# A change to a kernel

A Trainium2 kernel in raw Bass. Each change is traced through the code before it is run; then its result is given, and at the end why.

## The inputs

From the reference program:

~~~python
kernel_name = 'mk_adj_ffn_d1_adj_r2_b0a72b'
~~~

The reference program's inputs, by name, type and shape:

~~~text
x: float32 [64, 128, 256]
adj: float32 [64, 128, 128]
L0_gnn_Wv: float32 [256, 256]
L0_gnn_bv: float32 [256]
L0_gnn_aw: float32 [512, 1]
L0_gnn_ab: float32 [1]
L0_gnn_Wk: float32 [3, 256, 256]
L0_gnn_bk: float32 [3, 256]
L0_ffn_W_fc1: float32 [512, 256]
L0_ffn_b_fc1: float32 [512]
L0_ffn_W_in: float32 [2048, 512]
L0_ffn_conv_w: float32 [1024, 4]
L0_ffn_conv_b: float32 [1024]
L0_ffn_W_xproj: float32 [64, 1024]
L0_ffn_W_dt: float32 [1024, 32]
L0_ffn_b_dt: float32 [1024]
L0_ffn_A_log: float32 [1024, 16]
L0_ffn_D: float32 [1024]
L0_ffn_W_out: float32 [512, 1024]
L0_ffn_W_fc2: float32 [256, 512]
L0_ffn_b_fc2: float32 [256]
~~~

## The kernel

This version passes the check below. Parts that the changes do not touch are left out, as marked.

~~~python
from contextlib import ExitStack
import concourse.bass as bass
from concourse import mybir
F32 = mybir.dt.float32
ALU = mybir.AluOpType
ACT = mybir.ActivationFunctionType
BATCH, L, DIM = 64, 128, 256
P = 128
INNER = 1024
STATE = 16
RANK = 32
TAPS = 4
HID = 512
HOPS = 3
PAIR = 2
GROUPS = BATCH // PAIR
T = PAIR * L
KC = DIM // P
HC = HID // P
J = INNER // P
# ... lines 21 to 23 left out
JP = J // 2
U = JP * Q
# ... lines 26 to 33 left out
TURN = 10
U_STEPS = (0, 2, 4, 6)
Z_STEPS = (26, 27, 28, 29)
X_STEPS = (12, 13)
DT_STEPS = (15, 17, 19, 21)
EXP_STEPS = (19, 23)
LN_STEP = 25
SILU_U, SILU_Z = 10, 3
OUT_STEPS = {8: (0, 1, 2), 9: (3, 4, 5), 10: (6, 7)}
LAST_OUT = {20: (0, 1, 2, 3), 28: (4, 5)}
# ... lines 44 to 50 stand in the diff
ND = U - NP
def dve_before(v):
    return sum(1 for w in range(v) if w not in POOL_UNITS)
def pool_before(v):
    return sum(1 for w in POOL_UNITS if w < v)
# ... lines 56 to 62 stand in the diff
            return ctx.enter_context(nc.sbuf_tensor(name, shape, F32))
        def sem(name):
            return ctx.enter_context(nc.semaphore(name))
        wxz = sb("wxz", [P, KC, 2 * INNER])
        wo = sb("wo", [P, J, DIM])
        wx = sb("wx", [P, J, PROJ])
        rows = sb("rows", [P, INNER])
        wks = sb("wks", [P, HOPS, KC, DIM])
        wi_rep = sb("wi_rep", [P, KC, P])
        wj_rep = sb("wj_rep", [P, KC, P])
        ident = sb("ident", [P, P])
        decay = sb("decay", [P, J, STATE])
        bxz = sb("bxz", [P, 2 * J])
        chan = sb("chan", [P, TAPS + 3, J])
        bconv = sb("bconv", [P, J])
        edge = sb("edge", [P, J, TAPS - 1])
        part = sb("part", [P, TAPS - 1, J])
        c0 = sb("c0", [P, 2])
        halfs = sb("halfs", [P, PAIR])
        ones3 = rows[32:32 + HOPS, PAIR * DIM:PAIR * DIM + P]
        one1 = rows[64:65, PAIR * DIM:PAIR * DIM + P]
        wdt = rows[0:RANK, :]
        bk_row = rows[32:32 + HOPS, 0:PAIR * DIM]
        bo_row = rows[64:65, 0:PAIR * DIM]
        bc = sb("bc", [P, 2, 2, STATE, T])
        delta = sb("delta", [P, 2, J, T])
        relu = sb("relu", [P, J, T])
        u = sb("u", [P, 2, J, T])
        zs = sb("zs", [P, 2, J, T])
        xnT = sb("xnT", [P, 2, KC, T])
        st = sb("st", [P, SLOTS, SU, 2, T])
        du_sb = sb("du_sb", [P, 2, 2, T])
        diag = sb("diag", [P, J, P])
        dbc = sb("dbc", [PROJ, T])
        xg = sb("xg", [P, 2, PAIR, DIM])
        adjt = sb("adjt", [P, 2, PAIR, L])
        xn = sb("xn", [P, PAIR, DIM])
        xT = sb("xT", [P, KC, T])
        att = sb("att", [P, PAIR, L])
        x1k = sb("x1k", [P, PAIR, DIM])
        x2k = sb("x2k", [P, PAIR, DIM])
# ... lines 104 to 106 left out
        last_x = sb("last_x", [P, PAIR, DIM])
# ... lines 108 to 119 left out
        g0 = bank("g0", [P, 512])
        x_ps = d_ps[0:PROJ, 0, :]
        d_all = d_ps[:, :, :].rearrange("p j t -> p (j t)")
        y_all = y_ps[:, :, :].rearrange("p j t -> p (j t)")
        o_ps = g0[:, :].rearrange("p (b d) -> p b d", b=PAIR)
        f_ps = dec[:, 0, :, :, :].rearrange("p s j t -> p s (j t)")
# ... lines 126 to 133 left out
            return v
        s_winT = staged(HC, 2 * INNER).rearrange("p (c e) -> p c e", c=HC)
        s_fc1 = staged(HC, DIM).rearrange("p (c e) -> p c e", c=HC)
        s_wout = staged(HC, INNER).rearrange("p (c e) -> p c e", c=HC)
        s_fc2T = staged(HC, DIM).rearrange("p (c e) -> p c e", c=HC)
        s_wvT = staged(KC, DIM).rearrange("p (c e) -> p c e", c=KC)
        s_awrep = staged(2 * KC, P).rearrange("p (c e) -> p c e", c=2 * KC)
        s_aw = staged(2 * KC)
        s_bv = staged(KC)
        s_bvrep = staged(KC, P).rearrange("p (c e) -> p c e", c=KC)
# ... lines 144 to 150 stand in the diff
        u_mm z_mm u_biased z_biased taps silu_u silu_z proj_mm dbc_made bc_stored b_loaded c_loaded
        dt_mm abs_relu soft_exp soft_ln delta_made du_made du_copied
        decays injected p_injected scanned c_times summed y_gated out_mm finished out_stored"""
        S = {n: sem(n) for n in names.split()}
        def wait(eng, name, value):
            if isinstance(value, int) and value <= 0:
                return
            eng.wait_ge(S[name], value)
        def stand(eng):
            eng.sem_inc(S["stands"], 1)
# ... lines 161 to 172 left out
        def graph_steps(k, p, v, ends, begins):
            steps = []
            if ends and v < GRAPH_END:
                steps.append((k + 2, p, v + U - TURN))
            if begins and v >= TURN:
                steps.append((k + 3, 1 - p, v - TURN))
            return steps
        def has_previous(k):
            return not (isinstance(k, int) and k <= 0)
        block = ctx.enter_context(nc.Block())
        GRAPH_LOADS = [
# ... lines 184 to 191 stand in the diff
        ]
        FOLDS = KC * (2 * INNER // 512)
        @block.sync
        def _(sp):
            for dst, src in GRAPH_LOADS:
                sp.dma_start(dst, src).then_inc(S["w_graph"], 16)
            def body(sp, k, p, scan, dense, ends, begins):
                if not scan and not dense and not ends:
                    bias_columns(sp)
                g = k + 3
                if begins and not (isinstance(g, int) and g == 0):
                    wait(sp, "x1_stored", 16 * (g - 1))
                    stand(sp)
                    wait(sp, "normed", 2 * (g - 1))
                    stand(sp)
                    sp.dma_start(xg[:, 1 - p, :, :], x[bass.ds(g * PAIR, PAIR)].rearrange("b t d -> t b d")
                                 if not isinstance(g, int) else
                                 x[g * PAIR:(g + 1) * PAIR].rearrange("b t d -> t b d")).then_inc(S["x_loaded"], 16)
                    wait(sp, "alpha_made", g - 1)
                    stand(sp)
                    sp.dma_start(adjt[:, 1 - p, :, :], adjT[bass.ds(g * PAIR, PAIR)].rearrange("b j i -> j b i")
                                 if not isinstance(g, int) else
                                 adjT[g * PAIR:(g + 1) * PAIR].rearrange("b j i -> j b i")).then_inc(S["adj_loaded"], 16)
                if ends:
                    g = k + 2
                    wait(sp, "x1_made", g + 1)
                    stand(sp)
                    sp.dma_start(x1_dram[bass.ds(g, 1)].rearrange("a p n -> (a p) n")
                                 if not isinstance(g, int) else x1_dram[g],
                                 xg[:, p, :, :].rearrange("p b d -> p (b d)")).then_inc(S["x1_stored"], 16)
                if has_previous(k) and scan:
                    store_out(sp, k - 1)
                if scan:
                    wait(sp, "out_stored", 16 * k)
                    stand(sp)
# ... lines 227 to 232 stand in the diff
                    wait(sp, "dbc_made", g + 1)
                    stand(sp)
                    wait(sp, "b_loaded", 16 * g)
                    stand(sp)
                    sp.dma_start(bc_dram[r].rearrange("a (s t) -> (a s) t", s=STATE),
                                 dbc[RANK:PROJ, :]).then_inc(S["bc_stored"], 16)
                    wait(sp, "bc_stored", 16 * g + 16)
                    stand(sp)
                    wait(sp, "injected", ND * (g - 1))
                    stand(sp)
                    wait(sp, "p_injected", NP * (g - 1))
                    stand(sp)
                    if isinstance(g, int) and g == 1:
                        sp.wait_ge(S["wo_folded"], JP)
                    sp.dma_start(bc[:, r, 0, :, :].rearrange("p s t -> p (s t)"),
                                 bc_dram[r, 0:1].to_broadcast([P, STATE * T])).then_inc(S["b_loaded"], 16)
                    wait(sp, "c_times", U * (g - 1))
                    stand(sp)
                    sp.dma_start(bc[:, r, 1, :, :].rearrange("p s t -> p (s t)"),
                                 bc_dram[r, 1:2].to_broadcast([P, STATE * T])).then_inc(S["c_loaded"], 16)
# ... lines 253 to 262 stand in the diff
                stand(sp)
                sp.dma_start(out[bass.ds(g * PAIR, PAIR)].rearrange("b t d -> t b d")
                             if not isinstance(g, int) else
                             out[g * PAIR:(g + 1) * PAIR].rearrange("b t d -> t b d"),
                             last_x[:, :, :]).then_inc(S["out_stored"], 16)
            def tail(sp, k, p):
                store_out(sp, k - 1)
                sp.wait_ge(S["out_stored"], 16 * GROUPS)
                sp.wait_ge(S["x1_stored"], 16 * GROUPS)
# ... lines 272 to 274 left out
        def _(pool):
            def body(pool, k, p, scan, dense, ends, begins):
                r = 1 - p
                for v in range(U):
                    steps = graph_steps(k, p, v, ends, begins)
# ... lines 280 to 296 left out
                    if scan:
# ... lines 298 to 304 left out
                    if dense:
# ... lines 306 to 313 left out
            def sequence_starts(pool, g, r):
                wait(pool, "taps", CONV * (g + 1))
                first = u[:, r, :, :].rearrange("p j (b t) -> p j b t", b=PAIR)[:, :, :, 0:TAPS - 1]
                nc.gpsimd.tensor_tensor(first, first, edge[:, :, None, :].to_broadcast([P, J, PAIR, TAPS - 1]),
                                        ALU.add).then_inc(S["edged"], 1)
            def step_size(pool, g, r, i):
                if i == 0:
                    wait(pool, "soft_ln", g + 1)
                nc.gpsimd.tensor_tensor(delta[:, r, 2 * i:2 * i + 2, :], delta[:, r, 2 * i:2 * i + 2, :],
                                        relu[:, 2 * i:2 * i + 2, :], ALU.add).then_inc(S["delta_made"], 1)
            def step_input(pool, g, r, i):
                wait(pool, "delta_made", JP * g + i + 1)
                wait(pool, "du_copied", JP * g + i - 1)
                wait(pool, "p_injected", NP * g + pool_before(Q * (i - 1)) if i else NP * (g - 1) + pool_before(Q * (JP - 1)))
                nc.gpsimd.tensor_tensor(du_sb[:, i % 2, :, :], delta[:, r, 2 * i:2 * i + 2, :],
                                        u[:, r, 2 * i:2 * i + 2, :], ALU.mult).then_inc(S["du_made"], 1)
            def inject(pool, g, r, v):
# ... lines 331 to 333 left out
                wait(pool, "du_made", JP * g + i + 1)
# ... lines 335 to 337 left out
                                        ALU.mult).then_inc(S["p_injected"], 1)
            def c_product(pool, k, p, v):
                if v == 0:
                    wait(pool, "c_loaded", 16 * k + 16)
                wait(pool, "scanned", U * k + v + 1)
                q, sl = v % Q, v % SLOTS
                nc.gpsimd.tensor_tensor(st[:, sl, :, :, :], st[:, sl, :, :, :],
                                        bc[:, p, 1, SU * q:SU * q + SU, None, :].to_broadcast([P, SU, 2, T]),
                                        ALU.mult).then_inc(S["c_times"], 1)
# ... lines 347 to 352 stand in the diff
            nc.scalar.activation(wj_rep[:, :, :], g0[:, 0:KC * P].rearrange("p (c e) -> p c e", c=KC), ACT.Copy)
            nc.scalar.activation(wi_rep[:, :, :], g0[:, KC * P:2 * KC * P].rearrange("p (c e) -> p c e", c=KC),
                                 ACT.Copy)
            nc.scalar.activation(c0[:, 0:1], y_all[:, 0:1], ACT.Copy)
# ... lines 357 to 374 stand in the diff
                nc.scalar.activation(du[:, :, :], du_sb[:, i % 2, :, :], ACT.Copy).then_inc(S["du_copied"], 1)
            def decays(act, k, p, v):
                i, q = v // Q, v % Q
                if v == 0 and isinstance(k, int) and k == 0:
                    act.wait_ge(S["decay_neg"], 1)
                    act.wait_ge(S["dec_zeroed"], 1)
                if q == 0:
                    copy_du(act, k, p, i)
                    wait(act, "delta_made", JP * k + i + 1)
# ... lines 384 to 391 left out
            def body(act, k, p, scan, dense, ends, begins):
                r = 1 - p
                for v in range(U):
                    if dense and v - 1 in U_STEPS:
                        evacuate_u(act, k + 1, r, U_STEPS.index(v - 1))
                    if scan and v + 1 < U:
                        decays(act, k, p, v + 1)
                    if dense and v + 1 == U:
                        decays(act, k + 1, r, 0)
                    if dense:
                        dense_act(act, k + 1, r, v)
                    if scan and v == SILU_Z:
                        wait(act, "z_biased", J * k + J)
                        nc.scalar.activation(zs[:, p, :, :], zs[:, p, :, :], ACT.Silu).then_inc(S["silu_z"], 1)
                    if scan and v == FINISH_STEP and has_previous(k):
# ... lines 407 to 412 stand in the diff
                wait(act, "out_mm", k + 1)
                nc.scalar.activation(last_x[:, :, :], o_ps[:, :, :], ACT.Copy).then_inc(S["finished"], 1)
            def evacuate_u(act, g, r, i):
                wait(act, "u_mm", J // 2 * g + i + 1)
                wait(act, "summed", U * (g - 2) + Q * (i + 1))
                if isinstance(g, int) and g == 0 and i == 0:
                    act.wait_ge(S["bias_loaded"], 16)
                    act.wait_ge(S["bconv_made"], 1)
                for j in (2 * i, 2 * i + 1):
                    nc.scalar.activation(u[:, r, j, :], d_ps[:, j % 2, :], ACT.Identity, bias=bconv[:, j:j + 1],
                                         scale=chan[:, TAPS - 1, j:j + 1]).then_inc(S["u_biased"], 1)
            def dense_act(act, g, r, v):
                if v - 1 in Z_STEPS:
                    i = Z_STEPS.index(v - 1)
# ... lines 427 to 432 stand in the diff
                if v == SILU_U:
                    wait(act, "edged", g + 1)
                    nc.scalar.activation(u[:, r, :, :], u[:, r, :, :], ACT.Silu).then_inc(S["silu_u"], 1)
                if v - 1 == X_STEPS[1]:
                    wait(act, "proj_mm", g + 1)
                    wait(act, "bc_stored", 16 * g)
                    nc.scalar.activation(dbc[:, :], x_ps, ACT.Copy).then_inc(S["dbc_made"], 1)
# ... lines 440 to 445 stand in the diff
                        bias = chan[:, TAPS + 1, j:j + 1]
                        nc.scalar.activation(delta[:, r, j, :], d_ps[:, j % 2, :], ACT.Abs, bias=bias)
                        nc.scalar.activation(relu[:, j, :], d_ps[:, j % 2, :], ACT.Relu, bias=bias)\
                            .then_inc(S["abs_relu"], 1)
                if v in EXP_STEPS:
                    h = EXP_STEPS.index(v)
                    wait(act, "abs_relu", J * g + 4 * h + 4)
                    nc.scalar.activation(delta[:, r, 4 * h:4 * h + 4, :], delta[:, r, 4 * h:4 * h + 4, :],
                                         ACT.Exp, scale=-1.0).then_inc(S["soft_exp"], 1)
# ... lines 455 to 458 left out
            def graph_act(act, g, p, v):
# ... lines 460 to 469 left out
                if v == 8:
                    wait(act, "transposed", 2 * g + 1)
                    nc.scalar.activation(xT[:, :, :].rearrange("p c t -> p (c t)"), g0[:, :], ACT.Copy)\
                        .then_inc(S["xT_made"], 1)
                if v == 18:
                    wait(act, "x2k_mm", g + 1)
                    nc.scalar.activation(x2k[:, :, :].rearrange("p b d -> p (b d)"), g0[:, :], ACT.Copy)\
                        .then_inc(S["x2k_made"], 1)
                if v == 17:
                    wait(act, "rinv_made", g + 1)
                    for b in range(PAIR):
                        a = nc.scalar.activation(xn[:, b, 0:P], ident[:, :], ACT.Copy, scale=rinv[:, b:b + 1])
                    a.then_inc(S["rinv_diag"], 1)
                if v == 11:
                    wait(act, "e_mm", g + 1)
                    nc.scalar.activation(att[:, :, :].rearrange("p b i -> p (b i)"), g0[:, 0:T], ACT.Exp, bias=c0[:, 0:1])
                    nc.scalar.activation(g0[:, T:2 * T], g0[:, 0:T], ACT.Exp, bias=c0[:, 1:2], scale=0.2)\
                        .then_inc(S["e_exp"], 1)
                if v == 25:
                    wait(act, "x1k_mm", g + 1)
                    nc.scalar.activation(x1k[:, :, :].rearrange("p b d -> p (b d)"), g0[:, :], ACT.Copy)\
                        .then_inc(S["x1k_made"], 1)
                if v == 37:
                    wait(act, "transposed", 2 * g + 2)
                    wait(act, "z_mm", JP * (g - 1))
                    nc.scalar.activation(xnT[:, p, :, :].rearrange("p c t -> p (c t)"), g0[:, :], ACT.Copy)\
# ... lines 496 to 498 left out
        def _(pe):
            pe.wait_ge(S["w_graph"], 16 * len(GRAPH_LOADS))
            pe.wait_ge(S["reps_made"], 2)
            pe.wait_ge(S["memsets"], 1)
            for half in range(2):
                for c in range(KC):
                    for m in range(KC):
                        nc.tensor.matmul(g0[:, (half * KC + c) * P:(half * KC + c + 1) * P],
                                         s_wvT[:, m, c * P:(c + 1) * P], s_awrep[:, half * KC + m, :],
                                         start=(m == 0), stop=(m == KC - 1))
            for h in range(2 * KC):
                nc.tensor.matmul(y_all[:, 0:1], s_bvrep[:, h % KC, :], s_aw[:, h:h + 1],
                                 start=(h == 0), stop=False)
            nc.tensor.matmul(y_all[:, 0:1], one1, s_ab[64:65, :], start=False, stop=True).then_inc(S["attn_mm"], 1)
            pe.wait_ge(S["attn_made"], 1)
# ... lines 514 to 550 stand in the diff
                    for step in graph_steps(k, p, v, ends, begins):
# ... lines 552 to 558 stand in the diff
                            project_out(pe, k - 1, r, OUT_STEPS.get(v, ()), ends)
                        if not dense:
                            project_out(pe, k, p, LAST_OUT.get(v, ()), False)
                        if v == 0 and has_previous(k):
                            state_sum(pe, k - 1, r, U - 1)
                        if v % Q == 2:
                            state_sum(pe, k, p, v - 2)
                        if v % Q != 1 and v > 0:
                            state_sum(pe, k, p, v - 1)
            def state_sum(pe, k, p, v):
                i, q, sl = v // Q, v % Q, v % SLOTS
                if q == 0:
# ... lines 571 to 577 stand in the diff
                wait(pe, "c_times", U * k + v + 1)
                for s in range(SU):
                    mm = nc.tensor.matmul(y_all, ident[:, :], st[:, sl, s, :, :].rearrange("p j t -> p (j t)"),
                                          start=False, stop=(q == Q - 1 and s == SU - 1), skip_group_check=True)
                mm.then_inc(S["summed"], 1)
            def project_out(pe, k, p, blocks, ends):
                for j in blocks:
                    if j == 0:
                        if ends:
                            wait(pe, "x1_made", k + 4)
# ... lines 588 to 590 left out
                        nc.tensor.matmul(g0[:, :], one1, bo_row, start=True, stop=False, skip_group_check=True)
                    wait(pe, "y_gated", JP * k + j // 2 + 1)
                    if j == J - 1:
                        wait(pe, "x1_reloaded", 16 * k + 16)
                        nc.tensor.matmul(g0[:, :], ident[:, :], last_x[:, :, :].rearrange("p b d -> p (b d)"),
                                         start=False, stop=False, skip_group_check=True)
                    for b in range(PAIR):
                        mm = nc.tensor.matmul(o_ps[:, b, :], zs[:, p, j, b * L:(b + 1) * L], wo[:, j, :],
                                              start=False, stop=(j == J - 1), skip_group_check=True)
                    if j == J - 1:
                        mm.then_inc(S["out_mm"], 1)
            def dense_pe(pe, g, r, v, ends):
                if v in U_STEPS:
                    i = U_STEPS.index(v)
                    if i == 0:
# ... lines 606 to 612 stand in the diff
                        for c in range(KC):
                            mm = nc.tensor.matmul(d_ps[:, j % 2, :], wxz[:, c, j * P:(j + 1) * P],
                                                  xnT[:, r, c, :], start=(c == 0), stop=(c == KC - 1))
                    mm.then_inc(S["u_mm"], 1)
                if v in Z_STEPS:
# ... lines 618 to 623 stand in the diff
                        for c in range(KC):
                            mm = nc.tensor.matmul(d_ps[:, j % 2, :], wxz[:, c, INNER + j * P:INNER + (j + 1) * P],
                                                  xnT[:, r, c, :], start=(c == 0), stop=(c == KC - 1))
                    mm.then_inc(S["z_mm"], 1)
                if v in X_STEPS:
# ... lines 629 to 634 stand in the diff
                        mm.then_inc(S["proj_mm"], 1)
                if v in DT_STEPS:
                    m = DT_STEPS.index(v)
                    if m == 0:
                        wait(pe, "dbc_made", g + 1)
                    else:
                        wait(pe, "abs_relu", J * g + 2 * m)
                    for j in (2 * m, 2 * m + 1):
                        mm = nc.tensor.matmul(d_ps[:, j % 2, :], wdt[:, j * P:(j + 1) * P], dbc[0:RANK, :],
                                              start=True, stop=True)
                    mm.then_inc(S["dt_mm"], 1)
            def graph_pe(pe, g, p, v):
                if v == 6 or v == 35:
                    second = v == 35
# ... lines 649 to 654 stand in the diff
                        for b in range(PAIR):
                            mm = nc.tensor.transpose(g0[:, c * T + b * L:c * T + (b + 1) * L],
                                                     xn[:, b, c * P:(c + 1) * P], ident[:, :])
                    mm.then_inc(S["transposed"], 1)
                if v == 16:
                    wait(pe, "rinv_made", g + 1)
                    for b in range(PAIR):
                        mm = hop(b, 2, True, True)
                    mm.then_inc(S["x2k_mm"], 1)
                if v == 9:
                    wait(pe, "xT_made", g + 1)
                    for b in range(PAIR):
                        for c in range(KC):
                            cols = xT[:, c, b * L:(b + 1) * L]
                            nc.tensor.matmul(g0[:, b * L:(b + 1) * L], wi_rep[:, c, :], cols,
                                             start=(c == 0), stop=False)
                            mm = nc.tensor.matmul(g0[:, b * L:(b + 1) * L], cols, wj_rep[:, c, :],
                                                  start=False, stop=(c == KC - 1))
                    mm.then_inc(S["e_mm"], 1)
                if v == 14:
                    wait(pe, "alpha_made", g + 1)
                    for b in range(PAIR):
                        mm = nc.tensor.matmul(g0[:, b:b + 1], att[:, b, :], ones[:, 0:1], start=True, stop=True)
                    mm.then_inc(S["rowsum_mm"], 1)
                if v == 19:
                    wait(pe, "x2k_made", g + 1)
                    wait(pe, "rinv_diag", g + 1)
                    for b in range(PAIR):
                        mm = nc.tensor.matmul(g0[:, b * L:(b + 1) * L], ones[:, :], xn[:, b, 0:P], start=True, stop=True)
                    mm.then_inc(S["rinv_mm"], 1)
                if v in (22, 23):
# ... lines 686 to 688 left out
                    mm = nc.tensor.matmul(g0[:, b * DIM:(b + 1) * DIM], att[:, b, :], x2k[:, b, :],
                                          start=False, stop=True, skip_group_check=True)
                    if b == 1:
                        mm.then_inc(S["x1k_mm"], 1)
                if v in (26, 27):
                    b = v - 26
                    wait(pe, "x1k_made", g + 1)
                    if b == 0:
                        nc.tensor.matmul(g0[:, :], ones3, bk_row, start=True, stop=False, skip_group_check=True)
                    hop(b, 0, False, False)
                    mm = nc.tensor.matmul(g0[:, b * DIM:(b + 1) * DIM], att[:, b, :], x1k[:, b, :],
                                          start=False, stop=(b == PAIR - 1), skip_group_check=True)
                    if b == 1:
                        mm.then_inc(S["h_mm"], 1)
            def hop(b, n, opens, closes):
                for c in range(KC):
                    mm = nc.tensor.matmul(g0[:, b * DIM:(b + 1) * DIM], xT[:, c, b * L:(b + 1) * L], wks[:, n, c, :],
                                          start=(opens and c == 0), stop=(closes and c == KC - 1),
                                          skip_group_check=True)
                return mm
# ... lines 709 to 713 left out
        def _(dve):
# ... lines 715 to 718 left out
            dve.wait_ge(S["w_graph"], 16 * len(GRAPH_LOADS))
            nc.vector.tensor_copy(s_awrep, s_aw[:, :, None].to_broadcast([P, 2 * KC, P])).then_inc(S["reps_made"], 1)
            nc.vector.tensor_copy(s_bvrep, s_bv[:, :, None].to_broadcast([P, KC, P])).then_inc(S["reps_made"], 1)
            def inject(dve, k, p, v):
# ... lines 723 to 725 left out
                wait(dve, "du_copied", JP * k + i + 1)
# ... lines 727 to 750 left out
            def tap(dve, g, r, i, n):
                m, j, late = n // 2, 2 * i + n % 2, TAPS - 1 - n // 2
                if m == 0:
                    wait(dve, "u_biased", J * g + 2 * i + 2)
                else:
                    wait(dve, "taps", CONV * g + 6 * i + n - 1)
                dst = u[:, r, j, :].rearrange("p (b t) -> p b t", b=PAIR)[:, :, late:]
                src = d_ps[:, j % 2, :].rearrange("p (b t) -> p b t", b=PAIR)[:, :, 0:L - late]
                nc.vector.scalar_tensor_tensor(dst, src, chan[:, m, j:j + 1], dst, ALU.mult, ALU.add)\
                    .then_inc(S["taps"], 1)
            def conv_constants(dve):
                dve.wait_ge(S["bias_loaded"], 16)
                for m in range(TAPS - 1):
                    nc.vector.scalar_tensor_tensor(part[:, m, :], bxz[:, 0:J], -1.0, chan[:, m, :], ALU.mult, ALU.mult)\
                        .then_inc(S["edge_part"], 1)
                nc.vector.tensor_tensor(bconv[:, :], bxz[:, 0:J], chan[:, TAPS - 1, :], ALU.mult)\
                    .then_inc(S["edge_part"], 1)
                dve.wait_ge(S["edge_part"], 4)
                nc.vector.tensor_copy(edge[:, :, 2], part[:, 0, :])
                nc.vector.tensor_tensor(edge[:, :, 1], part[:, 0, :], part[:, 1, :], ALU.add).then_inc(S["edge_part"], 1)
                nc.vector.tensor_tensor(bconv[:, :], bconv[:, :], chan[:, TAPS, :], ALU.add).then_inc(S["edge_part"], 1)
                dve.wait_ge(S["edge_part"], 6)
                nc.vector.tensor_tensor(edge[:, :, 0], edge[:, :, 1], part[:, 2, :], ALU.add).then_inc(S["edge_part"], 1)
# ... lines 774 to 785 stand in the diff
                    wait(dve, "aggr", 2 * g + second)
                    stand(dve)
                    if second:
                        wait(dve, "x1_made", g + 1)
                    else:
                        wait(dve, "x_loaded", 16 * g + 16)
                    for b in range(PAIR):
                        a = nc.vector.bn_stats(bstat[:, b, :], xg[:, p, b, :])
                    a.then_inc(S["stats"], 1)
# ... lines 795 to 803 left out
                if (v, late) == (12, 1):
                    wait(dve, "e_exp", g + 1)
                    nc.vector.tensor_tensor(g0[:, 0:T], g0[:, T:2 * T], att[:, :, :].rearrange("p b i -> p (b i)"),
                                            ALU.max).then_inc(S["alpha_max"], 1)
                    wait(dve, "alpha_max", g + 1)
                    wait(dve, "adj_loaded", 16 * g + 16)
                    nc.vector.tensor_tensor(att[:, :, :].rearrange("p b i -> p (b i)"), g0[:, 0:T],
                                            adjt[:, p, :, :].rearrange("p b i -> p (b i)"), ALU.mult)\
                        .then_inc(S["alpha_made"], 1)
                if (v, late) == (15, 1):
                    wait(dve, "rowsum_mm", g + 1)
                    nc.vector.tensor_scalar(rowsum[:, :], g0[:, 0:PAIR], EPS_ROW, None, ALU.add)\
# ... lines 816 to 818 left out
                if (v, late) == (20, 1):
                    wait(dve, "rinv_mm", g + 1)
                    nc.vector.tensor_tensor(att[:, :, :].rearrange("p b i -> p (b i)"), g0[:, 0:T],
                                            att[:, :, :].rearrange("p b i -> p (b i)"), ALU.mult)\
                        .then_inc(S["att_made"], 1)
                if (v, late) == (29, 0):
                    wait(dve, "h_mm", g + 1)
                    x1 = xg[:, p, :, :].rearrange("p b d -> p (b d)")
                    nc.vector.scalar_tensor_tensor(x1, g0[:, :], 0.0, x1, ALU.max, ALU.add).then_inc(S["x1_made"], 1)
            def body(dve, k, p, scan, dense, ends, begins):
                r = 1 - p
                if dense and not scan:
# ... lines 831 to 838 stand in the diff
                    conv_constants(dve)
                for v in range(U):
                    steps = graph_steps(k, p, v, ends, begins)
                    if scan and v + 1 < U and v + 1 not in POOL_UNITS:
                        inject(dve, k, p, v + 1)
                    for step in steps:
                        graph_dve(dve, *step, 0)
                    if scan:
                        if v % Q == 2 and v >= Q:
                            gate(dve, k, p, v // Q - 1)
                        elif v % Q == 2 and has_previous(k):
                            gate(dve, k - 1, r, JP - 1)
# ... lines 851 to 858 stand in the diff
                gate(dve, k - 1, 1 - p, JP - 1)
            walk(dve, body, tail)
def kernel(**inputs):
    import numpy as np
    import concourse.bacc as bacc
    from concourse.bass_utils import run_bass_kernel_spmd
    a = {n: np.asarray(v) for n, v in inputs.items()}
    def chunks(w):
        return w.reshape(w.shape[0] // P, P, *w.shape[1:]).swapaxes(0, 1)
    g, f = "L0_gnn_", "L0_ffn_"
    ins = {
        "x": a["x"], "adjT": a["adj"].swapaxes(1, 2),
        "w_inT": chunks(a[f + "W_in"].T), "w_fc1": chunks(a[f + "W_fc1"]),
        "w_out": chunks(a[f + "W_out"]), "w_fc2T": chunks(a[f + "W_fc2"].T),
        "w_vT": chunks(a[g + "Wv"].T), "aw": chunks(a[g + "aw"][:, 0]), "bv": chunks(a[g + "bv"]),
        "ab": a[g + "ab"].reshape(1, 1), "wk": a[g + "Wk"].reshape(HOPS, KC, P, DIM).transpose(2, 0, 1, 3),
        "bk": a[g + "bk"], "b_fc1": chunks(a[f + "b_fc1"]),
        "conv_w": chunks(a[f + "conv_w"]).swapaxes(1, 2), "conv_b": chunks(a[f + "conv_b"]),
        "w_xT": chunks(a[f + "W_xproj"].T), "w_dtT": a[f + "W_dt"].T, "b_dt": chunks(a[f + "b_dt"]),
        "a_log": chunks(a[f + "A_log"]), "skip": chunks(a[f + "D"]), "b_fc2": a[f + "b_fc2"].reshape(1, DIM),
# ... lines 879 to 882 left out
    for name, v in ins.items():
        v = np.ascontiguousarray(v)
        arrays[name + "_dram"] = v
        args[name] = nc.dram_tensor(name + "_dram", v.shape, mybir.dt.from_np(v.dtype), kind="ExternalInput").ap()
    out = nc.dram_tensor("out_dram", (BATCH, L, DIM), F32, kind="ExternalOutput").ap()
# ... lines 888 to 890 left out
~~~

## The check

Each version is built for the chip and then run in the instruction-level simulator with its race detector on. The run must end, and the outputs must be finite and agree with the reference within bounds. A version can fail by a data race, a semaphore race, a deadlock, NaN or inf, wrong values, a read of memory that it has not written, or a refusal by the build. The simulator fills memory that was never written with NaN and refuses most reads of bytes that still belong to an earlier tile.

## Change 1, to the kernel above

~~~diff
--- before.py
+++ after.py
@@ -44,7 +44,9 @@
 FINISH_STEP = 12
 GRAPH_END = 16
 FOLD_STEP = 16
-FOLD_OUT = (1, 3, 5, 7)
+FOLD_OUT = (8, 9, 10, 11)
+Z_FOLDS = {(-2, 6): 4, (-1, 1): 5, (-1, 3): 6, (-1, 5): 7}
+Z_BIAS = {(-1, 7): 2, (-1, 9): 3}
 EDGE_STEP = 8
 CONV = (TAPS - 1) * J
 NP = len(POOL_UNITS)
@@ -56,7 +58,7 @@
 def build(nc, x, adjT, w_inT, w_fc1, w_out, w_fc2T, w_vT, aw, bv, ab, wk, bk, b_fc1, conv_w, conv_b,
           w_xT, w_dtT, b_dt, a_log, skip, b_fc2, ident_in, out):
     bc_dram = nc.dram_tensor("bc_dram", [2, 2, STATE * T], F32).ap()
-    bias_dram = nc.dram_tensor("bias_dram", [1, 2 * INNER], F32).ap()
+    bias_dram = nc.dram_tensor("bias_dram", [2, INNER], F32).ap()
     x1_dram = nc.dram_tensor("x1_dram", [GROUPS, P, PAIR * DIM], F32).ap()
     with ExitStack() as ctx:
         def sb(name, shape):
@@ -144,7 +146,7 @@
         s_bfc1 = staged(HC)
         s_ab = staged(1)
         s_alog = staged(J * STATE).rearrange("p (j s) -> p j s", j=J)
-        names = """stands w_graph w_dense memsets reps_made attn_mm attn_made fold_mm folded bias_mm bias_row bias_stored bias_loaded wo_mm wo_folded bconv_made edged edge_part decay_exp decay_neg
+        names = """stands w_graph w_fold w_dense memsets reps_made attn_mm attn_made fold_mm folded bias_mm bias_row bias_stored bias_loaded wo_mm wo_folded bconv_made edged edge_part decay_exp decay_neg
         dec_zeroed diag_made x_loaded adj_loaded stats aggr veps_made rstd_pow rstd_made normed transposed xT_made xnT_made
         x2k_mm x2k_made e_mm e_exp alpha_max alpha_made rowsum_mm rowsum_eps rinv_made rinv_diag rinv_mm att_made x1k_mm x1k_made
         h_mm x1_made x1_stored x1_reloaded
@@ -184,8 +186,9 @@
             (s_wvT, w_vT), (s_aw, aw), (s_bv, bv), (s_ab[64:65, :], ab), (ident[:, :], ident_in),
             (wks[:, :, :, :], wk), (rows[32:32 + HOPS, 0:DIM], bk), (rows[32:32 + HOPS, DIM:2 * DIM], bk),
         ]
+        FOLD_LOADS = [(s_fc1, w_fc1), (s_winT, w_inT), (s_bfc1, b_fc1)]
         DENSE_LOADS = [
-            (s_fc1, w_fc1), (s_winT, w_inT), (s_bfc1, b_fc1), (s_alog, a_log),
+            (s_alog, a_log),
             (chan[:, 0:TAPS, :], conv_w), (chan[:, TAPS, :], conv_b), (chan[:, TAPS + 1, :], b_dt),
             (chan[:, TAPS + 2, :], skip), (wx[:, :, :], w_xT), (wdt, w_dtT), (s_wout, w_out), (s_fc2T, w_fc2T),
             (rows[64:65, 0:DIM], b_fc2), (rows[64:65, DIM:2 * DIM], b_fc2),
@@ -227,6 +230,9 @@
                     sp.dma_start(last_x[:, :, :].rearrange("p b d -> p (b d)"),
                                  x1_dram[bass.ds(k, 1)].rearrange("a p n -> (a p) n")
                                  if not isinstance(k, int) else x1_dram[k]).then_inc(S["x1_reloaded"], 16)
+                if dense and not scan:
+                    bias_column(sp, 1)
+                    sp.wait_ge(S["folded"], FOLDS)
                 if dense:
                     g = k + 1
                     r = 1 - p
@@ -253,10 +259,13 @@
             def bias_columns(sp):
                 sp.dma_start(xg[:, 0, :, :], x[0:PAIR].rearrange("b t d -> t b d")).then_inc(S["x_loaded"], 16)
                 sp.dma_start(adjt[:, 0, :, :], adjT[0:PAIR].rearrange("b j i -> j b i")).then_inc(S["adj_loaded"], 16)
-                sp.wait_ge(S["bias_row"], 4)
-                sp.dma_start(bias_dram[0:1], relu[0:1, :, :].rearrange("p j t -> p (j t)")).then_inc(S["bias_stored"], 16)
-                sp.wait_ge(S["bias_stored"], 16)
-                sp.dma_start(bxz[:, :], bias_dram[0].rearrange("(j p) -> p j", p=P),
+                bias_column(sp, 0)
+            def bias_column(sp, half):
+                sp.wait_ge(S["bias_row"], 2 * half + 2)
+                sp.dma_start(bias_dram[half:half + 1], relu[0:1, JP * half:JP * half + JP, :].rearrange("p j t -> p (j t)"))\
+                    .then_inc(S["bias_stored"], 16)
+                sp.wait_ge(S["bias_stored"], 16 * half + 16)
+                sp.dma_start(bxz[:, J * half:J * half + J], bias_dram[half].rearrange("(j p) -> p j", p=P),
                              allow_slow_non_contiguous=True).then_inc(S["bias_loaded"], 16)
             def store_out(sp, g):
                 wait(sp, "finished", g + 1)
@@ -347,6 +356,8 @@
             walk(pool, body, lambda pool, k, p: None)
         @block.scalar
         def _(act):
+            for dst, src in FOLD_LOADS:
+                act.dma_start(dst, src).then_inc(S["w_fold"], 16)
             for dst, src in DENSE_LOADS:
                 act.dma_start(dst, src).then_inc(S["w_dense"], 16)
             act.wait_ge(S["attn_mm"], 1)
@@ -357,18 +368,25 @@
             nc.scalar.activation(c0[:, 1:2], y_all[:, 0:1], ACT.Copy, scale=0.2).then_inc(S["attn_made"], 1)
             def fold_out(act, v):
                 n = v - FOLD_STEP
-                if 0 <= n < FOLDS:
+                if 0 <= n < FOLDS // 2:
                     act.wait_ge(S["fold_mm"], n + 1)
-                    c, e = n // (FOLDS // KC), n % (FOLDS // KC)
-                    nc.scalar.activation(wxz[:, c, 512 * e:512 * e + 512], f_ps[:, n % 2, :], ACT.Copy)\
+                    nc.scalar.activation(wxz[:, n % KC, 512 * (n // KC):512 * (n // KC) + 512], f_ps[:, n % 2, :], ACT.Copy)\
                         .then_inc(S["folded"], 1)
-                if FOLDS <= n < FOLDS + 4:
-                    e = n - FOLDS
-                    act.wait_ge(S["bias_mm"], e + 1)
-                    nc.scalar.activation(relu[0:1, 2 * e:2 * e + 2, :].rearrange("p j t -> p (j t)"),
-                                         f_ps[0:1, e % 2, :], ACT.Copy).then_inc(S["bias_row"], 1)
-                if n == FOLDS + 4:
+                if n - FOLDS // 2 in (0, 1):
+                    bias_row(act, n - FOLDS // 2, f_ps[0:1, n % 2, :])
+                if n == FOLDS // 2 + 2:
+                    act.wait_ge(S["w_dense"], 16 * len(DENSE_LOADS))
                     nc.scalar.activation(decay[:, :, :], s_alog, ACT.Exp).then_inc(S["decay_exp"], 1)
+            def bias_row(act, e, src):
+                act.wait_ge(S["bias_mm"], e + 1)
+                nc.scalar.activation(relu[0:1, 2 * e:2 * e + 2, :].rearrange("p j t -> p (j t)"), src, ACT.Copy)\
+                    .then_inc(S["bias_row"], 1)
+            def fold_wo(act, v):
+                if v - 1 in FOLD_OUT:
+                    m = FOLD_OUT.index(v - 1)
+                    act.wait_ge(S["wo_mm"], m + 1)
+                    nc.scalar.activation(wo[:, 2 * m:2 * m + 2, :].rearrange("p j d -> p (j d)"), d_all if m % 2 == 0 else g0[:, :],
+                                         ACT.Copy).then_inc(S["wo_folded"], 1)
             def copy_du(act, k, p, i):
                 wait(act, "du_made", JP * k + i + 1)
                 wait(act, "injected", ND * k + dve_before(Q * i))
@@ -407,6 +425,10 @@
                         finish(act, k - 1)
                     if not scan and not dense and not ends:
                         fold_out(act, v)
+                    if dense and not scan and (k, v - 1) in Z_BIAS:
+                        bias_row(act, Z_BIAS[k, v - 1], y_all[0:1, :])
+                    if isinstance(k, int) and k == 0:
+                        fold_wo(act, v)
                     for step in graph_steps(k, p, v, ends, begins):
                         graph_act(act, *step)
             def finish(act, k):
@@ -427,6 +449,8 @@
                     wait(act, "z_mm", J // 2 * g + i + 1)
                     if i == 0:
                         wait(act, "out_mm", g - 1)
+                        if isinstance(g, int) and g == 0:
+                            act.wait_ge(S["bias_loaded"], 32)
                     for j in (2 * i, 2 * i + 1):
                         nc.scalar.activation(zs[:, r, j, :], d_ps[:, j % 2, :], ACT.Identity,
                                              bias=bxz[:, J + j:J + j + 1]).then_inc(S["z_biased"], 1)
@@ -440,6 +464,8 @@
                 if v - 1 in DT_STEPS:
                     m = DT_STEPS.index(v - 1)
                     wait(act, "dt_mm", J // 2 * g + m + 1)
+                    if isinstance(g, int) and g == 0 and m == 0:
+                        act.wait_ge(S["bias_stored"], 32)
                     wait(act, "delta_made", JP * (g - 1) + m + 1)
                     wait(act, "du_made", JP * (g - 2) + m + 1)
                     for j in (2 * m, 2 * m + 1):
@@ -514,37 +540,54 @@
             def fold(pe, v):
                 n = v - FOLD_STEP
                 if n == 0:
-                    pe.wait_ge(S["w_dense"], 16 * len(DENSE_LOADS))
-                if 0 <= n < FOLDS:
+                    pe.wait_ge(S["w_fold"], 16 * len(FOLD_LOADS))
+                if 0 <= n < FOLDS // 2:
                     wait(pe, "folded", n - 1)
-                    c, e = n // (FOLDS // KC), n % (FOLDS // KC)
-                    for m in range(HC):
-                        mm = nc.tensor.matmul(f_ps[:, n % 2, :], s_fc1[:, m, c * P:(c + 1) * P],
-                                              s_winT[:, m, 512 * e:512 * e + 512],
-                                              start=(m == 0), stop=(m == HC - 1))
-                    mm.then_inc(S["fold_mm"], 1)
-                if FOLDS <= n < FOLDS + 4:
-                    e = n - FOLDS
-                    wait(pe, "folded", min(FOLDS, FOLDS - 1 + e))
-                    wait(pe, "bias_row", e - 1)
-                    for m in range(HC):
-                        mm = nc.tensor.matmul(f_ps[0:1, e % 2, :], s_bfc1[:, m:m + 1],
-                                              s_winT[:, m, 512 * e:512 * e + 512],
-                                              start=(m == 0), stop=(m == HC - 1))
-                    mm.then_inc(S["bias_mm"], 1)
+                    fold_in(n, f_ps[:, n % 2, :])
+                if n - FOLDS // 2 in (0, 1):
+                    wait(pe, "folded", n - 1)
+                    fold_bias(n - FOLDS // 2, f_ps[0:1, n % 2, :])
+            def fold_z(pe, k, v):
+                if (k, v) in Z_FOLDS:
+                    n = Z_FOLDS[k, v]
+                    pe.wait_ge(S["folded"], n)
+                    fold_in(n, y_all)
+                if (k, v) in Z_BIAS:
+                    e = Z_BIAS[k, v]
+                    pe.wait_ge(S["folded"], FOLDS)
+                    pe.wait_ge(S["bias_row"], e)
+                    fold_bias(e, y_all[0:1, :])
+            def fold_in(n, dst):
+                c, e = n % KC, n // KC
+                for m in range(HC):
+                    mm = nc.tensor.matmul(dst, s_fc1[:, m, c * P:(c + 1) * P], s_winT[:, m, 512 * e:512 * e + 512],
+                                          start=(m == 0), stop=(m == HC - 1))
+                mm.then_inc(S["fold_mm"], 1)
+            def fold_bias(e, dst):
+                for m in range(HC):
+                    mm = nc.tensor.matmul(dst, s_bfc1[:, m:m + 1], s_winT[:, m, 512 * e:512 * e + 512],
+                                          start=(m == 0), stop=(m == HC - 1))
+                mm.then_inc(S["bias_mm"], 1)
             def fold_wo(pe, v):
                 if v not in FOLD_OUT:
                     return
                 m = FOLD_OUT.index(v)
-                wait(pe, "wo_folded", m)
+                if m == 0:
+                    pe.wait_ge(S["taps"], 2 * CONV)
+                if m == 1:
+                    pe.wait_ge(S["x1_made"], 3)
+                wait(pe, "wo_folded", m - 1)
+                dst = d_all if m % 2 == 0 else g0[:, :]
                 for j in range(2):
                     for c in range(HC):
-                        mm = nc.tensor.matmul(y_all[:, j * DIM:(j + 1) * DIM],
+                        mm = nc.tensor.matmul(dst[:, j * DIM:(j + 1) * DIM],
                                               s_wout[:, c, (2 * m + j) * P:(2 * m + j + 1) * P], s_fc2T[:, c, :],
                                               start=(c == 0), stop=(c == HC - 1))
                 mm.then_inc(S["wo_mm"], 1)
             def body(pe, k, p, scan, dense, ends, begins):
                 r = 1 - p
+                if dense and not scan:
+                    pe.wait_ge(S["w_dense"], 16 * len(DENSE_LOADS))
                 for v in range(U):
                     if dense:
                         dense_pe(pe, k + 1, r, v, ends)
@@ -552,7 +595,9 @@
                         graph_pe(pe, *step)
                     if not scan and not dense and not ends:
                         fold(pe, v)
-                    if dense and not scan:
+                    if not scan and ends:
+                        fold_z(pe, k, v)
+                    if isinstance(k, int) and k == 0:
                         fold_wo(pe, v)
                     if scan:
                         if has_previous(k):
@@ -571,7 +616,7 @@
                     wait(pe, "y_gated", JP * k + i)
                     if isinstance(k, int) and k == 0 and i == 0:
                         pe.wait_ge(S["diag_made"], J)
-                        pe.wait_ge(S["wo_folded"], JP)
+                        pe.wait_ge(S["bias_row"], 4)
                     for j in range(2):
                         nc.tensor.matmul(y_ps[:, j, :], diag[:, 2 * i + j, :], u[:, p, 2 * i + j, :],
                                          start=(j == 0), stop=False, skip_group_check=True)
@@ -606,7 +651,7 @@
                         wait(pe, "xnT_made", g + 1)
                         wait(pe, "z_biased", J * g)
                         if isinstance(g, int) and g == 0:
-                            pe.wait_ge(S["folded"], FOLDS)
+                            pe.wait_ge(S["folded"], FOLDS // 2)
                     else:
                         wait(pe, "taps", CONV * g + 6 * i)
                     for j in (2 * i, 2 * i + 1):
@@ -618,6 +663,8 @@
                     i = Z_STEPS.index(v)
                     if i == 0:
                         wait(pe, "abs_relu", J * g + J)
+                        if isinstance(g, int) and g == 0:
+                            pe.wait_ge(S["folded"], FOLDS)
                     else:
                         wait(pe, "z_biased", J * g + 2 * i)
                     for j in (2 * i, 2 * i + 1):
@@ -629,6 +676,8 @@
                     h = X_STEPS.index(v)
                     if h == 0:
                         wait(pe, "silu_u", g + 1)
+                        if isinstance(g, int) and g == 1:
+                            pe.wait_ge(S["wo_folded"], JP - 1)
                     for j in range(4 * h, 4 * h + 4):
                         mm = nc.tensor.matmul(x_ps, wx[:, j, :], u[:, r, j, :], start=(j == 0), stop=(j == J - 1))
                     if h == 1:
@@ -649,6 +698,8 @@
                     wait(pe, "normed", 2 * g + 1 + second)
                     if second:
                         wait(pe, "finished", g - 2)
+                        if isinstance(g, int) and g == 2:
+                            pe.wait_ge(S["wo_folded"], JP)
                     else:
                         wait(pe, "xnT_made", g)
                     for c in range(KC):
@@ -774,12 +825,12 @@
                 dve.wait_ge(S["edge_part"], 7)
                 nc.vector.tensor_tensor(bconv[:, :], bconv[:, :], edge[:, :, 0], ALU.subtract)\
                     .then_inc(S["bconv_made"], 1)
-            def fold_wo(dve, v):
-                if v - 1 in FOLD_OUT:
-                    m = FOLD_OUT.index(v - 1)
-                    wait(dve, "wo_mm", m + 1)
-                    nc.vector.tensor_copy(wo[:, 2 * m:2 * m + 2, :].rearrange("p j d -> p (j d)"), y_all)\
-                        .then_inc(S["wo_folded"], 1)
+            def keep_z_fold(dve, k, v):
+                if (k, v - 1) in Z_FOLDS:
+                    n = Z_FOLDS[k, v - 1]
+                    dve.wait_ge(S["fold_mm"], n + 1)
+                    nc.vector.tensor_copy(wxz[:, n % KC, 512 * (n // KC):512 * (n // KC) + 512], y_all)\
+                        .then_inc(S["folded"], 1)
             def graph_dve(dve, g, p, v, late):
                 if (v, late) in ((2, 0), (31, 0)):
                     second = v == 31
@@ -831,8 +882,9 @@
                     dve.wait_ge(S["decay_exp"], 1)
                     nc.vector.tensor_scalar(decay[:, :, :], decay[:, :, :], -1.0, None, ALU.mult)\
                         .then_inc(S["decay_neg"], 1)
-                    dve.wait_ge(S["bias_row"], 4)
+                    dve.wait_ge(S["bias_row"], 2)
                     nc.vector.memset(dec[:, :, :, :, :], 0.0).then_inc(S["dec_zeroed"], 1)
+                    dve.wait_ge(S["w_dense"], 16 * len(DENSE_LOADS))
                     for j in range(J):
                         nc.vector.tensor_scalar(diag[:, j, :], ident[:, :], chan[:, TAPS + 2, j:j + 1], None, ALU.mult)\
                             .then_inc(S["diag_made"], 1)
@@ -851,8 +903,8 @@
                         scan_unit(dve, k, p, v)
                     if dense:
                         conv(dve, k + 1, r, v)
-                    if dense and not scan:
-                        fold_wo(dve, v)
+                    if not scan and ends:
+                        keep_z_fold(dve, k, v)
                     for step in steps:
                         graph_dve(dve, *step, 1)
             def tail(dve, k, p):
~~~

### Trace

1. Hunks in order.
- Constants: `FOLD_OUT` becomes 8..11; `Z_FOLDS` and `Z_BIAS` are new.
- `bias_dram` becomes [2, INNER].
- A new semaphore `w_fold` and a split of the loads into FOLD_LOADS and DENSE_LOADS.
- SP: `bias_column(sp, 1)` and a `folded` wait at the dense-only body; `bias_columns` handles half 0 only.
- ACT: `fold_out` does 4 folds and 2 bias rows; a new `bias_row` and `fold_wo`; waits on `bias_loaded` 32 and `bias_stored` 32.
- PE: `fold`, `fold_z`, `fold_in`, `fold_bias`; `fold_wo` into `d_all` and `g0` at k=0; changed waits in `state_sum`, u, z, x and transpose steps.
- DVE: `keep_z_fold` replaces `fold_wo`; the `bias_row` wait drops to 2; a `w_dense` wait is added.

2. Sizes. INNER=1024, J=8, JP=4, KC=2, HC=4, T=256, so FOLDS = 2*4 = 8. The graph reaches step 37 at local step 15 through `v + U - TURN`, which gives U=32 and Q=8. `walk` is left out; flags and prior int tests (`k == 0`, `g == 1`) indicate k=-3 fold, k=-2 ends, k=-1 dense, k=0 first scan, all ints.

3. Body k=-3, PE v=16..21. n=0..3 write `f_ps[:, n % 2]` and wait `folded` n-1, so each bank is evacuated first. The bias uses n=4 (bank 0, `folded` 3 covers n=2) and n=5 (bank 1, `folded` 4 covers n=3). ACT at v=16..21 waits `fold_mm` n+1, then `bias_mm` 1 and 2. Destination: `wxz[:, n % 2, 512*(n//2)]` covers columns 0..1023 for n<4. PE reads s_fc1, s_winT, s_bfc1 after `w_fold` 48, the full total. Graph steps of group 0 interleave: PE v=19 waits `xT_made` from ACT v=18, and ACT v=18 waits `fold_mm` 3 from PE v=18; no cycle.

4. Is anything from DENSE_LOADS read too early? ACT waits the full count before `s_alog`; DVE before `chan`; PE at the start of k=-1, before wx, wdt, s_wout, bo_row. ACT's own `chan` reads come after its wait on its queue. The full total is the only value waited for, so out-of-order DMA completion does no harm.

5. Z folds in `y_all`. (-2,6): n=4 waits `folded` 4; DVE v=7 waits `fold_mm` 5, copies, `folded`=5. (-1,1): n=5 waits 5, DVE v=2. (-1,3): waits 6, DVE v=4. (-1,5): waits 7, DVE v=6 makes 8. Each wait frees the bank before the next matmul. Columns: n=4..7 give e=2,3 and both c, the z half. ACT increments 1..4 and DVE's 5..8 are ordered by PE's wait for 4. The setup value in `y_all[:, 0:1]` was read before `attn_made`, which PE waits for.

6. Bias rows 2 and 3. PE (-1,7) waits `folded` 8 and `bias_row` 2; ACT v=8 reads `y_all[0:1]`. PE (-1,9) waits `bias_row` 3; ACT v=10 makes 4. `state_sum` at k=0 waits `bias_row` 4 before opening `y_ps`, which implies all DVE reads too. No bank collision remains there.

7. Can `bias_loaded` 16 be met by a mix of two loads? Half 1's load follows `bias_row` 4, made by ACT at v=10. ACT at v=1 runs `evacuate_u`, which waits `bias_loaded` 16 and `bconv_made`; the latter follows DVE's own wait for 16. Both 16-waits precede the second load's issue. `bias_stored` is likewise serial: SP waits 16 before the second store. The Trainium skill warns of two DMAs in flight on one semaphore; here only one is.

8. Relu bytes. Half 1 reads `relu[0:1, 4:8]`, 1024 floats, matching rows 2e..2e+1 for e=2,3. ACT overwrites relu at v=16 only after `bias_stored` 32. Does SP get there? SP at k=-1 waits `x1_made` 2 (DVE local 7) and `bias_row` 4 (ACT v=10), both before v=16; no deadlock. The z evacuation waits `bias_loaded` 32.

9. Staging under `bc`. `staged` is left out. Its printed shapes sum to about 63,000 bytes and bc has 65,536; s_winT, allocated first, is exactly 32 KiB, the size of `bc[:, 0]`, if staging starts there. That fits SP's waits: group 0's load follows `folded` 8 and `bias_row` 4, the last s_winT read; group 1's load follows `wo_folded` JP. s_wout would sit in the half still idle during k=0. The printed lines give no sign otherwise.

10. `fold_wo` at k=0. m=0 on `d_all` waits `taps` 48, all taps of groups 0 and 1; taps follow `u_biased`, so ACT's reads are also over. m=1 on `g0` waits `x1_made` 3, group 2's step 29 at local 7, the last reader of `g0` before step 35 at local 13. `project_out` for k-1 does not run at k=0. m=2 waits `wo_folded` 1, m=3 waits 2: each bank's previous copy. X step v=12 waits 3, so `d_all` is drained; transposes of group 2 wait 4. Each start matmul clears only bits, and the j=0 group is closed before j=1 starts.

11. Could PE v=8 waiting for taps hang? `state_sum` for unit 7 now stands behind it. Before that, sums through unit 6 are done. DVE conv must finish near v=8 since pool's EDGE_STEP is 8 (conv itself is left out). The existing order at v=10, inject(11) before the gate that frees unit 8's sum, requires SLOTS of at least 4, so inject(9) or (10) needs at most unit 6. Gate at v=10 needs sum 8, which PE completes at v=8. The taps arrive.

12. ACT side: v=9 waits `wo_mm` 1 after issuing decays(10); DVE's taps need only earlier decays. ACT v=10 SILU waits `edged`, from pool after taps. ACT v=12 makes `wo_folded` 4; PE v=13 and SP then go on. PE reaches `project_out` in k=1 having waited for 4.

13. u at k=-1 v=0 waits `folded` 4, the u half; z waits 8. DVE's `dec` memset waits `bias_row` 2, after the last `f_ps` read by ACT's in-order queue. Operands are legal: ACT and DVE read PSUM and write fp32 SBUF; outputs are one bank each.

14. Weighing: no fault found. The riskiest access is `fold_wo` borrowing `d_all` and `g0` in k=0, closed by the `taps` 48, `x1_made` 3 and `wo_folded` 3 and 4 waits. The remaining doubt is the unseen staging layout and conv timing. The forecast is a pass.

Verdict before the run: it passes the check (chance of passing: 84 in 100).

### Result

The version failed with a semaphore race.

~~~text
SemaphoreRace: SP (I-70) increments semaphore 124:adj_loaded from 16 to 32 and is not ordered after DVE (I-5194)'s wait for it >= 16, which can be met by SP (I-61) (incremented it to 16) and also by this update: on hardware the wait may pass after either.
~~~

## Trying a fix

I-61 is SP's `adjT` load for group 0 in `bias_columns`; I-70 is group 1's, at k=-2. I-5194 is DVE's wait for 16 at group 0's step 12, v=22 of k=-3. For g=1 the printed `x1_stored`, `normed` and `alpha_made` waits are all for 0 and skipped. Formerly `bias_row` 4, from v=27, held SP back: its matmul stood behind PE's `alpha_made` 1 at v=24. `bias_column(sp, 0)` now asks only for `bias_row` 2, from v=21, so I-70 may precede DVE's wait. A repair must order I-70 behind that wait; `alpha_made` 1 directly before it does so and leaves the split bias store alone. Group 1's `x_loaded` needs nothing: `bias_row` 2 still follows PE's `normed` 1 wait at v=16.

~~~diff
--- before.py
+++ after.py
@@ -212,4 +212,6 @@
                                  x[g * PAIR:(g + 1) * PAIR].rearrange("b t d -> t b d")).then_inc(S["x_loaded"], 16)
                     wait(sp, "alpha_made", g - 1)
+                    if isinstance(g, int) and g == 1:
+                        sp.wait_ge(S["alpha_made"], 1)
                     stand(sp)
                     sp.dma_start(adjt[:, 1 - p, :, :], adjT[bass.ds(g * PAIR, PAIR)].rearrange("b j i -> j b i")
~~~

DVE raises `alpha_made` to 1 only after its `adj_loaded` wait, so group 1's load can no longer meet that wait. DVE needs only group 0's load, already issued, so no cycle arises. Group 2's load keeps its `x1_stored` 16 wait, unchanged by the change. The remaining risk is a second fault hidden by the first, in the left-out staging layout or in the borrowed `d_all` and `g0` banks. Chance of passing: 80 in 100.

The patched version passed the check.

The run confirms that ordering group 1's `adjt` load behind `alpha_made` 1 removes the race, and that no second fault was hidden in the simulated run; the patched version was not run on a chip. It cures the fault. SP's later work at k=-2 now waits for DVE's v=22 of k=-3, a point that the old `bias_row` 4 also came after. The split bias store is kept. The try said that a repair must order I-70 behind DVE's wait, which is too strict: ordering it after I-61's increment, for instance by a wait on SP for `adj_loaded` 16, would also be safe. Its word that group 1's `x_loaded` needs nothing rests on how `normed` is made, which stands in left-out lines; the passing run agrees with it.

## Why change 1 failed

A wait for at least a count must not be satisfiable by a later update that is ordered neither after the wait nor after the increments it counted. That rule is the race detector's, settled from its source. Before the change SP's wait for `bias_row` 4 gave this order, through PE's earlier wait for `alpha_made` 1; a wait for 2 does not.

A run on the chip could go wrong: the Trainium skill's DMA page says that two DMAs in flight sharing a semaphore can let the wait pass before the first has landed, so `adjt` could be read stale. Between the two issues SP waits for `bias_row` 2 and `bias_stored` 16, but neither is a wait for the first load.

The trace in hindsight. Step 1 reduced the hunk to "`bias_columns` handles half 0 only" and did not record that SP's wait there fell from `bias_row` 4 to 2. Step 7 then tested semaphore mixing for `bias_loaded` and `bias_stored` alone, and step 13 treated the lowered value only for DVE's `dec` memset. No step visited `adj_loaded`. The unexamined assumption was that SP's old wait protected only the bias row. Step 14's finding of no fault, with its doubt placed on the staging layout and the conv timing, was therefore false.

The facts to test it were at hand: step 3 had the second bias row at v=21, and `TURN = 10` puts DVE's step 12 at v=22. Step 7's claim of one DMA in flight holds for the two bias semaphores it names. The patched version leaves those lines as they were.

To carry over. When a change lowers the value of a wait or moves it earlier, list every increment, by a DMA or not, that the old wait held back, on that engine or through others, and whose semaphore has an older waiter. Check that each is still ordered after that waiter's wait or after the increments which the wait counts, especially in first trips where other waits have value 0.
